# Edge-record scatter paced by four rotating completion semaphores, and the source sweep's one-hot step row moved to PSUM

A Trainium2 kernel in raw Bass, reviewed for correctness before it was run.

## The reference

~~~python
import numpy as np
import jax
import jax.numpy as jnp
def _softmax(x, axis=-1):
    return jax.nn.softmax(x, axis=axis)
def _gelu(x):
    return jax.nn.gelu(x, approximate=True)
def _silu(x):
    return jax.nn.silu(x)
def _sigmoid(x):
    return jax.nn.sigmoid(x)
def _layernorm(x, axis=-1, eps=1e-05):
    m = jnp.mean(x, axis=axis, keepdims=True)
    v = jnp.var(x, axis=axis, keepdims=True)
    return (x - m) / jnp.sqrt(v + eps)
def _scatter_add(tgt, idx, src, axis=0):
    return tgt.at[idx].add(src)
def _segment_sum(src, seg, n):
    return jax.ops.segment_sum(src, seg, n)
kernel_name = 'mk_gnn_resnorm_d4_gnn_r8_49c298'
def setup_inputs(seed: int=0):
    np.random.seed(seed)
    _w = jnp.asarray
    def _rec_inputs():
        import jax
        import jax.numpy as jnp
        _gk = jax.random.key(seed)
        x = -0.0005121 + 1.001 * jax.random.normal(jax.random.fold_in(_gk, 1), (12500, 32), jnp.float32)
        _s = jax.random.randint(jax.random.fold_in(_gk, 2), (200000,), 0, 12500, jnp.int32)
        _d = jax.random.randint(jax.random.fold_in(_gk, 3), (200000,), 0, 12500, jnp.int32)
        _loop = jnp.arange(12500, dtype=jnp.int32)
        src = jnp.concatenate([_s, _d, _loop])
        dst = jnp.concatenate([_d, _s, _loop])
        _o = jnp.argsort(dst, stable=True)
        src = src[_o]
        dst = dst[_o]
        edge_attr_32 = -8.16379e-05 + 0.999858 * jax.random.normal(jax.random.fold_in(_gk, 12), (412500, 32), jnp.float32)
        edge_weight = jax.random.uniform(jax.random.fold_in(_gk, 14), (412500,), jnp.float32, 0.0, 1)
        return (x, src, dst, edge_attr_32, edge_weight)
    x, src, dst, edge_attr_32, edge_weight = _rec_inputs()
    def _L0_gnn_setup():
        import jax, jax.numpy as jnp
        import numpy as np
        N_NODES = 12500
        N_EDGES = 200000
        D_FEAT = 32
        key = jax.random.key(seed)
        k1, k2, k3 = jax.random.split(key, 3)
        features = jax.random.normal(k1, (N_NODES, D_FEAT), dtype=jnp.float32)
        src = jax.random.randint(k2, (N_EDGES,), 0, N_NODES, dtype=jnp.int64)
        dst = jax.random.randint(k3, (N_EDGES,), 0, N_NODES, dtype=jnp.int64)
        return {'features': features, 'src': src, 'dst': dst}
    _L0_gnn_all = _L0_gnn_setup()
    _L0_gnn_in = {k: v for k, v in _L0_gnn_all.items() if k in ()}
    del _L0_gnn_all
    def _L1_gnn_setup():
        import jax, jax.numpy as jnp
        import numpy as np
        N_NODES = 12500
        N_EDGES = 400000
        D = 32
        N_LAYERS = 5
        def _gine_layer(x, edge_attr, src, dst, eps_l, W1_l, b1_l, W2_l, b2_l, n_nodes):
            msg = jax.nn.relu(x[src] + edge_attr)
            agg = jax.ops.segment_sum(msg, dst, num_segments=n_nodes)
            h = (1.0 + eps_l) * x + agg
            h = jax.nn.relu(h @ W1_l.T + b1_l)
            return h @ W2_l.T + b2_l
        key = jax.random.key(seed)
        ks = jax.random.split(key, 8)
        x = jax.random.normal(ks[0], (N_NODES, D), dtype=jnp.float32)
        edge_attr = jax.random.normal(ks[1], (N_EDGES, D), dtype=jnp.float32)
        edge_index = jax.random.randint(ks[2], (2, N_EDGES), 0, N_NODES, dtype=jnp.int64)
        eps = jnp.zeros((N_LAYERS,), dtype=jnp.float32)
        scale = 1.0 / np.sqrt(D)
        W1 = jax.random.normal(ks[3], (N_LAYERS, D, D), dtype=jnp.float32) * scale
        b1 = jax.random.normal(ks[4], (N_LAYERS, D), dtype=jnp.float32) * scale
        W2 = jax.random.normal(ks[5], (N_LAYERS, D, D), dtype=jnp.float32) * scale
        b2 = jax.random.normal(ks[6], (N_LAYERS, D), dtype=jnp.float32) * scale
        return {'x': x, 'edge_attr': edge_attr, 'eps': eps, 'W1': W1, 'b1': b1, 'W2': W2, 'b2': b2, 'edge_index': edge_index}
    _L1_gnn_all = _L1_gnn_setup()
    _L1_gnn_in = {k: v for k, v in _L1_gnn_all.items() if k in ('eps', 'W1', 'b1', 'W2', 'b2')}
    del _L1_gnn_all
    def _L2_gnn_setup():
        import jax, jax.numpy as jnp
        import numpy as np
        N_NODES = 12500
        N_EDGES = 200000
        F_IN = 32
        F_OUT = 32
        key = jax.random.key(seed)
        kx, kr, kc, kv, kw = jax.random.split(key, 5)
        x = jax.random.normal(kx, (N_NODES, F_IN), dtype=jnp.float32)
        rows = jnp.sort(jax.random.randint(kr, (N_EDGES,), 0, N_NODES, dtype=jnp.int64))
        cols = jax.random.randint(kc, (N_EDGES,), 0, N_NODES, dtype=jnp.int64)
        vals = jax.random.uniform(kv, (N_EDGES,), dtype=jnp.float32)
        weight = jax.random.normal(kw, (F_IN, F_OUT), dtype=jnp.float32) / np.sqrt(F_IN)
        return {'x': x, 'rows': rows, 'cols': cols, 'vals': vals, 'weight': weight}
    _L2_gnn_all = _L2_gnn_setup()
    _L2_gnn_in = {k: v for k, v in _L2_gnn_all.items() if k in ('weight',)}
    del _L2_gnn_all
    def _L3_gnn_setup():
        import jax, jax.numpy as jnp
        import numpy as np
        N_NODES = 12500
        N_EDGES = 250000
        C = 32
        key = jax.random.key(seed)
        k1, k2, k3, k4 = jax.random.split(key, 4)
        x = jax.random.normal(k1, (N_NODES, C), dtype=jnp.float32)
        edge_index = jax.random.randint(k2, (2, N_EDGES), 0, N_NODES, dtype=jnp.int64)
        initrange = 0.1
        w_src = jax.random.uniform(k3, (C,), dtype=jnp.float32, minval=-initrange, maxval=initrange)
        w_tgt = jax.random.uniform(k4, (C,), dtype=jnp.float32, minval=-initrange, maxval=initrange)
        gate_bias = jnp.zeros((1,), dtype=jnp.float32)
        return {'x': x, 'edge_index': edge_index, 'w_src': w_src, 'w_tgt': w_tgt, 'gate_bias': gate_bias}
    _L3_gnn_all = _L3_gnn_setup()
    _L3_gnn_in = {k: v for k, v in _L3_gnn_all.items() if k in ('w_src', 'w_tgt', 'gate_bias')}
    del _L3_gnn_all
    return {'x': x, 'src': src, 'dst': dst, 'edge_attr_32': edge_attr_32, 'edge_weight': edge_weight, 'L1_gnn_eps': _L1_gnn_in['eps'], 'L1_gnn_W1': _L1_gnn_in['W1'], 'L1_gnn_b1': _L1_gnn_in['b1'], 'L1_gnn_W2': _L1_gnn_in['W2'], 'L1_gnn_b2': _L1_gnn_in['b2'], 'L2_gnn_weight': _L2_gnn_in['weight'], 'L3_gnn_w_src': _L3_gnn_in['w_src'], 'L3_gnn_w_tgt': _L3_gnn_in['w_tgt'], 'L3_gnn_gate_bias': _L3_gnn_in['gate_bias']}
def reference(x, src, dst, edge_attr_32, edge_weight, L1_gnn_eps, L1_gnn_W1, L1_gnn_b1, L1_gnn_W2, L1_gnn_b2, L2_gnn_weight, L3_gnn_w_src, L3_gnn_w_tgt, L3_gnn_gate_bias):
    import jax
    import jax.numpy as jnp
    def _L0_gnn_ref(features, src, dst):
        import jax, jax.numpy as jnp
        import numpy as np
        N_NODES = 12500
        N_EDGES = 200000
        D_FEAT = 32
        messages = features[src]
        h = jax.ops.segment_sum(messages, dst, num_segments=N_NODES)
        return h
    def _L1_gnn_ref(x, edge_attr, eps, W1, b1, W2, b2, edge_index):
        import jax, jax.numpy as jnp
        import numpy as np
        N_NODES = 12500
        N_EDGES = 400000
        D = 32
        N_LAYERS = 5
        def _gine_layer(x, edge_attr, src, dst, eps_l, W1_l, b1_l, W2_l, b2_l, n_nodes):
            msg = jax.nn.relu(x[src] + edge_attr)
            agg = jax.ops.segment_sum(msg, dst, num_segments=n_nodes)
            h = (1.0 + eps_l) * x + agg
            h = jax.nn.relu(h @ W1_l.T + b1_l)
            return h @ W2_l.T + b2_l
        src = edge_index[0]
        dst = edge_index[1]
        n_nodes = x.shape[0]
        out = x
        for l in range(N_LAYERS):
            out = jax.nn.relu(_gine_layer(x, edge_attr, src, dst, eps[l], W1[l], b1[l], W2[l], b2[l], n_nodes))
        return out
    def _L2_gnn_ref(x, rows, cols, vals, weight):
        import jax, jax.numpy as jnp
        import numpy as np
        N_NODES = 12500
        N_EDGES = 200000
        F_IN = 32
        F_OUT = 32
        gathered = x[cols] * vals[:, None]
        z = jax.ops.segment_sum(gathered, rows, num_segments=x.shape[0])
        return z @ weight
    def _L3_gnn_ref(x, edge_index, w_src, w_tgt, gate_bias):
        import jax, jax.numpy as jnp
        import numpy as np
        N_NODES = 12500
        N_EDGES = 250000
        C = 32
        N = x.shape[0]
        src = edge_index[0]
        dst = edge_index[1]
        ones = jnp.ones(src.shape[0], dtype=x.dtype)
        deg = jax.ops.segment_sum(ones, src, num_segments=N)
        deg_inv_sqrt = jnp.where(deg > 0, deg ** (-0.5), 0.0)
        norm = deg_inv_sqrt[src] * deg_inv_sqrt[dst]
        x_j = x[src]
        x_i = x[dst]
        gate = jax.nn.sigmoid(x_j @ w_src + x_i @ w_tgt + gate_bias[0])
        msg = (norm * gate)[:, None] * x_j
        out = jax.ops.segment_sum(msg, dst, num_segments=N)
        return out
    edge_index = jnp.stack([src, dst])
    x = _layernorm(x + _L0_gnn_ref(x, src, dst), axis=-1)
    x = _layernorm(x + _L1_gnn_ref(x, edge_attr_32, L1_gnn_eps, L1_gnn_W1, L1_gnn_b1, L1_gnn_W2, L1_gnn_b2, edge_index), axis=-1)
    x = _layernorm(x + _L2_gnn_ref(x, src, dst, edge_weight, L2_gnn_weight), axis=-1)
    x = _layernorm(x + _L3_gnn_ref(x, edge_index, L3_gnn_w_src, L3_gnn_w_tgt, L3_gnn_gate_bias), axis=-1)
    return x
_drawn_inputs = setup_inputs
def setup_inputs(seed=0):
    import zlib
    import numpy as np
    out = dict(_drawn_inputs(seed))
    spreads = {'L1_gnn_eps': (0.0, 0.8)}
    factors = {'L1_gnn_b1': 8.0, 'L1_gnn_b2': 2.786, 'L3_gnn_w_src': 8.0, 'L3_gnn_w_tgt': 8.0}
    for name, (base, spread) in spreads.items():
        noise = np.random.default_rng([zlib.crc32(name.encode()), seed]).standard_normal(out[name].shape)
        drawn = base * np.exp(spread * noise) if base else spread * noise
        out[name] = jnp.asarray(drawn.astype(out[name].dtype))
    for name, factor in factors.items():
        out[name] = (out[name] * factor).astype(out[name].dtype)
    return out
~~~

## The kernel before

This version passed the check below.

Parts that the change does not touch are left out, as marked.

~~~python
from contextlib import ExitStack
import concourse.bass as bass
from concourse import mybir
F32 = mybir.dt.float32
BF16 = mybir.dt.bfloat16
F8 = mybir.dt.float8e4
I32 = mybir.dt.int32
ALU = mybir.AluOpType
ACT = mybir.ActivationFunctionType
X = mybir.AxisListType.X
P = 128
D = 32
G = 62
EC = P * G
HB = 98
NP = HB * P
BG = 14
BPC = HB // BG
SBG = 10
SBPC = -(-HB // SBG)
ROWS = P * HB
REC = D + 1
WIN = 256
YA = D + 1
BANK = 512
EPS = 1e-5
TILE = 125
QUAD = 4
FILLS = 16
RUN = 8
SPANS = ((0, 16), (16, 32), (32, 48), (48, 62))
BATCH = 8
class Chunk:
    def __init__(self, turn, slot):
        self.turn, self.slot = turn, slot
        self.number = 2 * turn + slot
class Block:
    layout = (BPC, BG)
    def __init__(self, turn, place):
        self.turn, self.place = turn, place
        self.per_chunk, self.n = self.layout
        self.per_turn = 2 * self.per_chunk
        self.number = self.per_turn * turn + place
        self.chunk = 2 * turn + place // self.per_chunk
        self.par = place // self.per_chunk
        self.b = place % self.per_chunk
        self.slot = place % 2
# ... lines 48 to 51 left out
    def ahead(self, k):
        past, place = divmod(self.place + k, self.per_turn)
        return type(self)(self.turn + past, place)
class SourceBlock(Block):
    layout = (SBPC, SBG)
def build_program(nc, x, src, dst, edge_attr, edge_weight, eps, w1, b1, w2, b2, w_lin, w_src, w_tgt,
                  gate_bias, out):
    N = x.shape[0]
    E = src.shape[0]
    L = eps.shape[0]
    NCH = -(-E // EC)
    TURNS = NCH // 2
    BLOCKS = NCH * BPC
    SBLOCKS = NCH * SBPC
    FULL = (NCH - 1) * EC
    LAST_P = (E - FULL) // G
    LAST_G = (E - FULL) % G
    NT = NP + 2 * P
    QUADS = E // (QUAD * TILE)
    TILES = QUAD * QUADS
    REST = N - (P - 1) * HB
    assert NCH % 2 == 0 and x.shape[1] == D and 0 < REST <= HB
    assert 96 <= LAST_P < P - 1 and LAST_G > 0 and E % (QUAD * TILE) == 0
    slot_dram = [nc.dram_tensor(f"slot_table{c}", (ROWS + EC, REC), F32, kind="Internal").ap() for c in range(NCH)]
    row_dram = nc.dram_tensor("row_table", (NCH, 2, HB, P), BF16, kind="Internal").ap()
    near_dram = nc.dram_tensor("source_marks", (NCH, P, HB * P // 2), BF16, kind="Internal").ap()
    far_dram = nc.dram_tensor("target_marks", (NCH, BPC, P, BG * P), BF16, kind="Internal").ap()
    w_dram = nc.dram_tensor("slot_weight", (NCH, P, HB), F32, kind="Internal").ap()
    x2p_dram = nc.dram_tensor("x2_parts", (NT, 3 * D), BF16, kind="Internal").ap()
    bp_dram = nc.dram_tensor("target_parts", (NT, 4), BF16, kind="Internal").ap()
    t_dram = nc.dram_tensor("node_table", (NT, D), F32, kind="Internal").ap()
    y_dram = nc.dram_tensor("gated_table", (NT, D + 2), F32, kind="Internal").ap()
    z_dram = nc.dram_tensor("sum_table", (NT, REC), F32, kind="Internal").ap()
    with ExitStack() as ctx:
        def sb(name, shape, dt=F32, scope=ctx):
            return scope.enter_context(nc.sbuf_tensor(name, shape, dt))
        def sem(name):
            return ctx.enter_context(nc.semaphore(name))
        banks = ctx.enter_context(nc.psum_tensor("banks", [P, 8, BANK], F32))
# ... lines 91 to 200 left out
        class GeneralRoom:
            def __init__(self, words):
                at = [0]
                def take(n, dt=F32):
                    at[0] += n
                    piece = words[0:TILE, at[0] - n:at[0]]
                    return piece if dt is F32 else piece.bitcast(dt)
                self.ends = take(2 * QUAD, I32).rearrange("p (a j) -> p a j", a=2)
                self.attr = take(QUAD * D).rearrange("p (j f) -> p j f", f=D)
# ... lines 210 to 223 left out
        def far(bank, first, n):
            return banks[:, bank, first:first + n].bitcast(BF16).rearrange("p (h t) -> p h t", t=2)
        words_of = lambda tile: tile[:, :, :].rearrange("p h t -> p (h t)").bitcast(F32)
        far_d = far(5, 0, WIN)
        groups = [range(h, min(h + 4, HB)) for h in range(0, HB, 4)]
        made, numbered, edges_in, x_in, cleared = (sem("made"), sem("numbered"), sem("edges_in"),
                                                   sem("x_in"), sem("cleared"))
        lows_made, lows_turned, base_made, base_spread, digits_made = (
            sem("lows_made"), sem("lows_turned"), sem("base_made"), sem("base_spread"), sem("digits_made"))
        hot_h_made, grouped, group_copied, prefixed, prefix_copied = (
            sem("hot_h_made"), sem("grouped"), sem("group_copied"), sem("prefixed"), sem("prefix_copied"))
        ranked, moved_made, moved_done, lodl_made, rows_turned, rows_copied = (
            sem("ranked"), sem("moved_made"), sem("moved_done"), sem("lodl_made"), sem("rows_turned"),
            sem("rows_copied"))
        rows_out = [sem(f"rows_out{s}") for s in (0, 1)]
        recs_in = [sem(f"recs_in{s}") for s in (0, 1)]
        slots_zeroed = [sem(f"slots_zeroed{s}") for s in (0, 1)]
        scattered = [sem(f"scattered{s}") for s in (0, 1)]
        staged, spent = sem("staged"), sem("spent")
        worst_made, worst_summed, flagged = sem("worst_made"), sem("worst_summed"), sem("flagged")
        hot_t_made = [sem(f"hot_t_made{q}") for q in range(4)]
        hot_d_made = [sem(f"hot_d_made{q}") for q in range(4)]
        gathered = [sem(f"gathered{q}") for q in range(4)]
        taken = [sem(f"taken{q}") for q in range(4)]
        first_made = {q: sem(f"first_made{q}") for q in (1, 2, 3)}
        rest_made = {q: sem(f"rest_made{q}") for q in (1, 2, 3)}
        second_made = {q: sem(f"second_made{q}") for q in (1, 2, 3)}
        msg_made = {q: sem(f"msg_made{q}") for q in (1, 2, 3)}
        summed = [sem(f"summed{q}") for q in range(4)]
        added = {q: sem(f"added{q}") for q in (0, 1, 3)}
        near_kept, near_out = sem("near_kept"), sem("near_out")
        far_kept, far_out = sem("far_kept"), [sem(f"far_out{s}") for s in (0, 1)]
        lo_in = [sem(f"lo_in{r}") for r in range(SBPC)]
# ... lines 257 to 275 left out
        stored = [sem(f"stored{q}") for q in range(4)]
        deg_made, deg_rooted = sem("deg_made"), sem("deg_rooted")
        ends_in, extra_in = lo_in[0:4], lo_in[4]
        rows_got = [[hot_t_made[j] for j in range(QUAD)], [hot_d_made[j] for j in range(QUAD)]]
        ends_got = rec_back[0:QUAD]
        tile_out = [dl_in[0:QUAD], [taken[j] for j in range(QUAD)]]
        keys_made, keys_turned = lo_in[5:7]
        same_made, tile_sum, totals_made = rec_back[4:7]
        tiles_done, z_zeroed, z_back = dl_in[4:7]
        gate_in, gate_out = chunk_in[0]
        quads_done = chunk_in[1][0]
        gen_ready = w_copied
        before_used, parts_made, passed = sem("before_used"), sem("parts_made"), sem("passed")
        def tables_zeroed(j):
            return 16 + 16 * min(BATCH * (j + 1), NCH - 2)
        def wait_alone(eng, semaphore, value):
            eng.wait_ge(semaphore, value)
            eng.sem_inc(passed, 1)
        def chunks(eng, first=0):
            with eng.Fori(first, TURNS - 1) as i:
                for slot in (0, 1):
                    yield Chunk(i, slot), False
            for slot in (0, 1):
                yield Chunk(TURNS - 1, slot), slot == 1
        def sweep(eng):
            with eng.Fori(0, TURNS - 1) as i:
                for place in range(14):
                    yield Block(i, place), 14
            for place in range(14):
                yield Block(TURNS - 1, place), 13 - place
        def source_sweep(eng):
            with eng.Fori(0, TURNS - 1) as i:
                for place in range(2 * SBPC):
                    yield SourceBlock(i, place), 2 * SBPC
            for place in range(2 * SBPC):
                yield SourceBlock(TURNS - 1, place), 2 * SBPC - 1 - place
        def straight():
            for n in range(BLOCKS):
                yield Block(n // 14, n % 14), BLOCKS - 1 - n
        def window_base(eng, entry):
            reg = eng.alloc_register(nc.get_next_instruction_name() + "_base")
            eng.load([reg], windows[0:1, bass.ds(entry, 1)])
            return eng.snap(reg, donate=True, min_val=0, max_val=NP)
        def fast_or_general(eng, fast, general):
            eng.wait_ge(flagged, 1)
            irregular = eng.value_load(flag[0:1, 0:1], min_val=0, max_val=1)
            with eng.If(irregular < 1):
                fast()
            with eng.Else():
                general()
        def node_view(table, cols):
            return table[0:NP, cols].rearrange("(l h) f -> l h f", h=HB)
        row = lambda v: v.rearrange("(a n) -> a n", a=1)
        last_layer = L - 1
# ... lines 330 to 332 left out
        def _(sp):
# ... lines 334 to 344 left out
                sp.dma_start(dst_n[p:p + 1, NCH - 1, :], row(dst[E - G:E])).then_inc(edges_in, 16)
            def zero_slots(number, zeroed):
                sp.dma_start(slot_dram[number][0:ROWS, :].rearrange(
                    "(p r) q -> p (r q)", p=P).rearrange("p (a w) -> p a w", a=BG),
                    zeros[:, :].unsqueeze(1).to_broadcast([P, BG, BG * REC // 2])
                ).then_inc(zeroed, 16)
            def zero_batch(j):
                sp.wait_ge(slots_zeroed[0], tables_zeroed(j - 1))
                for number in range(2 + BATCH * j, min(2 + BATCH * (j + 1), NCH)):
                    zero_slots(number, slots_zeroed[0])
            def load_recs(c):
                for k, (first, end) in enumerate(SPANS):
                    if c.turn and end < G:
                        sp.wait_ge(spent, (len(SPANS) - 1) * (c.number - 2) + k + 1)
                    elif c.turn:
                        sp.wait_ge(scattered[c.slot], 16 * G * c.turn)
                    sp.dma_start(recs[:, c.slot, first:end, 0:D],
                                 edge_attr[bass.ds(c.number * EC, EC), :].rearrange(
                                     "(p g) f -> p g f", g=G)[:, first:end, :]).then_inc(recs_in[c.slot], 16)
                sp.dma_start(w_now[:, c.slot, :],
                             edge_weight[bass.ds(c.number * EC, EC)].rearrange("(p g) -> p g", g=G)
                             ).then_inc(recs_in[c.slot], 16)
            def load_last_recs(c):
                mid_row = FULL + LAST_P * G
                sp.dma_start(recs[0:LAST_P, c.slot, :, 0:D],
                             edge_attr[FULL:mid_row, :].rearrange("(p g) f -> p g f", g=G)
                             ).then_inc(recs_in[c.slot], 16)
                sp.dma_start(recs[LAST_P:LAST_P + 1, c.slot, 0:LAST_G, 0:D],
                             edge_attr[mid_row:E, :].rearrange("(p g) f -> p g f", p=1)
                             ).then_inc(recs_in[c.slot], 16)
                sp.dma_start(w_now[0:LAST_P, c.slot, :],
# ... lines 376 to 384 left out
            sp.dma_start(xs[P - 1:P, 0:REST, :], x[(P - 1) * HB:N, :].rearrange("(l h) f -> l h f", h=REST)
                         ).then_inc(x_in, 16)
            sp.dma_start(x2p_dram[NP:NT, :].rearrange("(a p) q -> p a q", p=P),
                         zeros[:, 0:3 * D].bitcast(BF16).rearrange("p (a q) -> p a q", a=2)
                         ).then_inc(nodes_zeroed, 16)
            with nc.allow_non_contiguous_dma(reason="rows of four"):
                sp.dma_start(bp_dram[NP:NT, :].rearrange("(a p) q -> p a q", p=P),
                             zeros[:, 0:4].bitcast(BF16).rearrange("p (a q) -> p a q", a=2)
                             ).then_inc(nodes_zeroed, 16)
            zero_batch(0)
            for number in range(2, NCH):
                c = Chunk(number // 2, number % 2)
                if number < NCH - 1:
                    load_recs(c)
                else:
                    sp.wait_ge(scattered[c.slot], 16 * G * c.turn)
                    load_last_recs(c)
                if BATCH * (number - 1) + 2 < NCH:
                    zero_batch(number - 1)
            sp.wait_ge(nodes_zeroed, 32)
            def load_params(layer):
                room = rooms[layer]
                if layer == 1:
                    sp.wait_ge(params_cleared[1], 2)
                    for q in range(4):
                        d = slice(q * D, (q + 1) * D)
                        sp.dma_start(room.w1_row[d, d], w1[last_layer, :, :]).then_inc(params_in[1], 16)
                        sp.dma_start(room.w2_row[d, d], w2[last_layer, :, :]).then_inc(params_in[1], 16)
                        sp.dma_start(room.b1_col[d, :], b1[last_layer, :].rearrange("(n a) -> n a", a=1)
                                     ).then_inc(params_in[1], 16)
                    sp.dma_start(room.b2_all, b2[last_layer:last_layer + 1, :].to_broadcast([P, D])
# ... lines 416 to 433 left out
            def load_dl(blk):
                sp.dma_start(dl_bc[:, blk.across],
                             row_dram[bass.ds(blk.chunk, 1), 1, blk.h0:blk.h0 + BG, :]
                             .rearrange("c h r -> c (h r)").to_broadcast([P, BG * P])
                             ).then_inc(dl_in[blk.b], 16)
            def load_near(blk):
                sp.dma_start(near3[:, halves(blk)], near_dram[bass.ds(blk.chunk, 1), :, halves(blk)].rearrange(
                    "c p s -> (c p) s")).then_inc(lo_in[blk.b], 16)
            def load_far(blk):
                sp.dma_start(dl_bc[:, blk.across],
                             far_dram[bass.ds(blk.chunk, 1), blk.b, :, :].rearrange("c p s -> (c p) s")
                             ).then_inc(dl_in[blk.b], 16)
            def load_chunk(q, chunk, par):
                base = window_base(sp, chunk + 1)
                if q == 0:
                    sp.dma_start(x_win[:, par, :, :], x2p_dram[bass.ds(base, WIN), :].rearrange(
                        "(a p) f -> p a f", p=P)).then_inc(chunk_in[0][par], 16)
                    sp.dma_start(w_chunk[:, par, :], w_dram[bass.ds(chunk, 1), :, :].rearrange(
                        "c p h -> (c p) h")).then_inc(chunk_in[0][par], 16)
                else:
                    with nc.allow_non_contiguous_dma(reason="rows of four"):
                        sp.dma_start(b_win[:, par, :, :], bp_dram[bass.ds(base, WIN), :].rearrange(
                            "(a p) f -> p a f", p=P)).then_inc(chunk_in[1][par], 16)
            def fast():
                load_params(1)
# ... lines 459 to 535 left out
        def _(pool):
# ... lines 537 to 547 left out
            for tile, pattern, base, mult in (
                    (part_col[:, 0:1], [[0, 1]], 0, 1), (part_col[:, 1:2], [[0, 1]], 1, 1),
                    (part_col[:, 2:3], [[0, 1]], 1 + P, 1), (iota_h[:, :, :], [[1, HB], [0, 2]], 0, 0),
                    (iota_r[:, :, :], [[1, P], [0, 2]], 0, 0), (iota_d[:, :, :], [[1, WIN], [0, 2]], 1, 0), (edge_no[:, :], [[1, G]], 0, G)):
                pool.iota(tile, pattern=pattern, base=base, channel_multiplier=mult,
                          allow_small_or_imprecise_dtypes=True).then_inc(numbered, 1)
            def scatter_chunk(c, loads):
                pool.wait_ge(ranked, c.number + 1)
                pool.wait_ge(recs_in[c.slot], 16 * (len(SPANS) + 1) * c.turn + 16 * loads)
                if c.turn == 0:
                    pool.wait_ge(slots_zeroed[c.slot], 16)
                else:
                    pool.wait_ge(slots_zeroed[0], tables_zeroed((c.number - 2) // BATCH))
                pool.tensor_copy(idx_now[:, c.slot, :], idx[:, c.number, :]).then_inc(staged, 1)
                pool.tensor_copy(recs[:, c.slot, :, D], w_now[:, c.slot, :]).then_inc(staged, 1)
                pool.wait_ge(staged, 2 * c.number + 2)
                for g in range(G):
                    pool.indirect_dma_start(
                        out=slot_dram[c.number], out_offset=bass.IndirectOffsetOnAxis(ap=idx_now[:, c.slot, g:g + 1], axis=0),
                        in_=recs[:, c.slot, g, :], in_offset=None).then_inc(scattered[c.slot], 16)
                    if g % RUN == RUN - 1:
                        pool.wait_ge(scattered[c.slot], 16 * (G * c.turn + g + 1))
                    if g + 1 in (16, 32, 48):
                        pool.sem_inc(spent, 1)
            for number in range(NCH):
                scatter_chunk(Chunk(number // 2, number % 2), 4 if number == NCH - 1 else len(SPANS) + 1)
            for slot in (0, 1):
                pool.wait_ge(scattered[slot], 16 * G * TURNS)
            def fast():
                pool.wait_ge(flagged, 1)
            def general():
                pool.affine_select(out=gen.lower, in_=ones[0:TILE, 0:TILE], compare_op=ALU.is_gt, fill=0.0,
                                   base=0, pattern=[[-1, TILE]], channel_multiplier=1).then_inc(gen_ready, 1)
                pool.iota(gen.dump, pattern=[[0, 1]], base=NP, channel_multiplier=1,
                          allow_small_or_imprecise_dtypes=True).then_inc(gen_ready, 1)
                for layer in range(4):
                    table = general_tables[layer]
                    cols = table.shape[1]
                    half, past = layer // 2, 16 * QUADS * (layer % 2)
                    if layer:
                        pool.wait_ge(stored[layer - 1], 48 if layer == 3 else 16)
                    pool.wait_ge(z_zeroed, 16 * (layer + 1))
                    with pool.Fori(0, QUADS) as t:
                        wait_alone(pool, ends_in[layer], 32 * t + 32)
                        for j in range(QUAD):
                            near = 1 if layer == 2 else 0
                            pool.indirect_dma_start(
                                out=gen.got[:, 0:cols], out_offset=None, in_=table,
                                in_offset=bass.IndirectOffsetOnAxis(ap=gen.ends[:, near, j:j + 1], axis=0)
                            ).then_inc(rows_got[half][j], 16)
                            if layer == 3:
                                pool.indirect_dma_start(
                                    out=gen.got2[:, 0:cols], out_offset=None, in_=table,
                                    in_offset=bass.IndirectOffsetOnAxis(ap=gen.ends[:, 1, j:j + 1], axis=0)
                                ).then_inc(ends_got[j], 16)
                            wait_alone(pool, totals_made, QUAD * t + (TILES * layer + j + 1))
                            pool.indirect_dma_start(
                                out=z_dram, out_offset=bass.IndirectOffsetOnAxis(ap=gen.target, axis=0),
                                in_=gen.totals, in_offset=None, compute_op=ALU.add).then_inc(tile_out[half][j], 16)
                            wait_alone(pool, tile_out[half][j], 16 * t + (past + 16))
                        pool.sem_inc(quads_done, 1)
                    pool.sem_inc(tiles_done, 1)
            fast_or_general(pool, fast, general)
        across = lambda v: v.unsqueeze(2).to_broadcast([P, HB, D])
        along = lambda v: v.unsqueeze(1).to_broadcast([P, HB, D])
        @block.vector
        def _(dve):
# ... lines 615 to 718 left out
            def nodes(layer, sums, fast):
# ... lines 720 to 788 left out
                if layer == 2:
# ... lines 790 to 798 left out
                    dve.drain()
                    v.tensor_scalar(room.b, room.b, room.bias, None, ALU.add)
                    dve.drain()
                    if fast:
                        v.tensor_copy(room.b_left, room.b)
                        v.memset(room.b_parts, 0.0)
                        v.memset(agg3[:, :], 0.0)
                        dve.drain()
                        split(lambda q: parts3[:, :, q, 0:D], room.hs)
                        split(lambda q: parts3[:, :, q, D], room.a)
                        split(lambda q: room.b_parts[:, :, q], room.b_left)
                dve.drain().then_inc(ready[layer], 1)
            def make_hot_d(q, blk, hot):
                dve.wait_ge(summed[q], blk.number + 1)
                half = blk.n // 2
                ids = lodl[:, bass.ds(blk.chunk, 1), HB + blk.h0:HB + blk.h0 + blk.n].rearrange(
                    "p c (a t) -> p (c a) t", t=2)
                steps = far_d if q == 1 else iota_d[:, :, :]
                v.tensor_tensor(hot[:, blk.slot, 0:half], ids.unsqueeze(2).to_broadcast([P, half, WIN, 2]),
                                steps.unsqueeze(1).to_broadcast([P, half, WIN, 2]), ALU.is_equal
                                ).then_inc(hot_d_made[q], 1)
            def make_hot_t(q, blk):
                dve.wait_ge(lo_in[blk.b], 16 * blk.chunk + (16 + 16 * NCH * q))
                dve.wait_ge(gathered[q], blk.number + 1)
                if q == 1:
                    dve.wait_ge(near_kept, blk.number + 1)
                v.tensor_scalar(hot_t[:, blk.slot, 0:blk.n * P], lo_bc[:, blk.across], part_col[:, 0:1], None,
                                ALU.is_equal).then_inc(hot_t_made[q], 1)
            def make_hot_td(q, blk):
                dve.wait_ge(dl_in[blk.b], 16 * blk.chunk + (16 + 16 * NCH * (q - 2)))
                dve.wait_ge(gathered[q], blk.number + 1)
                dve.wait_ge(far_kept, 2 * blk.number + 2)
                for k in (0, 1):
                    v.tensor_scalar(hot_td[:, blk.slot, k, :], dl_bc[:, blk.across], part_col[:, 1 + k:2 + k], None,
                                    ALU.is_equal).then_inc(hot_t_made[q], 1)
            def add_sums(q, table, before_chunk, par, seen):
                dve.wait_ge(summed[q], seen)
                base = window_base(dve, before_chunk)
                dve.drain()
                nodes_of = table[0:3 * D, bass.ds(base, WIN)]
                v.tensor_tensor(nodes_of, nodes_of, banks[0:3 * D, 6 + par, 0:WIN], ALU.add).then_inc(added[q], 1)
            def start_sweep(q):
                if q != 2:
                    dve.sem_inc(added[q], 1)
            def sum_sources():
                start_sweep(0)
                first = SourceBlock(0, 0)
                make_hot_t(0, first)
                make_hot_t(0, first.ahead(1))
                for blk, more in source_sweep(dve):
                    if more >= 2:
                        make_hot_t(0, blk.ahead(2))
                    make_hot_d(0, blk, hot_d)
                    if blk.b == 1:
                        add_sums(0, agg, blk.chunk, 1 - blk.par, blk.number + 1)
                add_sums(0, agg, NCH, 1, SBLOCKS + 2)
                dve.drain().then_inc(added[0], 1)
            def sum_edges():
                start_sweep(1)
                v.tensor_copy(banks[:, 5, 0:WIN], words_of(iota_d))
                dve.drain()
                def take(blk):
                    dve.wait_ge(gathered[1], blk.number + 3)
                    dve.wait_ge(rec_back[blk.b], 16 * blk.chunk + 16)
                    v.tensor_tensor(total[:, blk.slot], banks[:, blk.slot, 0:BG * D].rearrange(
                        "p (g f) -> p g f", f=D), rec_in[:, blk.b, :, 0:D], ALU.add).then_inc(taken[1], 1)
# ... lines 865 to 868 left out
                for blk, more in sweep(dve):
# ... lines 870 to 878 left out
                    if blk.b == 1:
                        add_sums(1, agg, blk.chunk, 1 - blk.par, blk.number + 1)
                    dve.wait_ge(second_made[1], blk.number + 1)
                    v.tensor_tensor(part(2), left[:, blk.slot], part(1), ALU.subtract).then_inc(msg_made[1], 1)
                add_sums(1, agg, NCH, 1, BLOCKS + 2)
                dve.drain().then_inc(added[1], 1)
            def sum_targets():
                def take(blk):
                    dve.wait_ge(gathered[2], blk.number + 3)
                    dve.wait_ge(chunk_in[0][blk.par], 32 * blk.turn + 32)
                    v.tensor_tensor(total3[:, blk.slot], banks[:, 7, 0:BG * D].rearrange("p (g f) -> p g f", f=D),
                                    w_chunk[:, blk.par, blk.h0:blk.h0 + BG].unsqueeze(2).to_broadcast([P, BG, D]),
# ... lines 891 to 913 left out
            def make_hot_s(blk):
# ... lines 915 to 919 left out
                v.tensor_scalar(msg_z[:, blk.slot, :, D],
                                lodl[:, bass.ds(blk.chunk, 1), HB + blk.h0:HB + blk.h0 + BG].rearrange(
                                    "p c g -> p (c g)"), 0.5, None, ALU.is_ge).then_inc(hot_d_made[2], 1)
            def sum_gated():
                start_sweep(3)
# ... lines 925 to 955 left out
            def fast():
                dve.wait_ge(moved_done, NCH + 1)
                for slot in (0, 1):
                    dve.wait_ge(rows_out[slot], 16 * (TURNS + 1))
                dve.wait_ge(x_in, 32)
                v.tensor_copy(room01.hs, xs[:, :, :])
# ... lines 962 to 973 left out
            def general():
                dve.wait_ge(moved_done, NCH + 1)
                for slot in (0, 1):
                    dve.wait_ge(rows_out[slot], 16 * (TURNS + 1))
                dve.wait_ge(x_in, 32)
                dve.wait_ge(gen_ready, 2)
# ... lines 980 to 1031 left out
        def _(act):
# ... lines 1033 to 1051 left out
            def copy_moved(c):
# ... lines 1053 to 1055 left out
                act.wait_ge(rows_turned, c.number + 1)
                act.wait_ge(rows_out[c.slot], 16 * c.turn + 16)
                s.copy(rows_now[:, c.slot, :], banks[0:HB, 6, 0:2 * P]).then_inc(rows_copied, 1)
                act.wait_ge(rows_copied, c.number + 2)
# ... lines 1060 to 1067 left out
            for slot in (0, 1):
                act.wait_ge(rows_out[slot], 16 * (TURNS + 1))
            def root(layer):
                act.wait_ge(centred[layer], 1)
                s.activation(stat[:, :], stat[:, :], ACT.Sqrt, bias=eps_col[:, :], scale=1.0 / D
                             ).then_inc(rooted[layer], 1)
            def nodes(layer):
# ... lines 1075 to 1086 left out
                if layer == 1:
                    copy_rows(0)
                    for g in range(len(groups)):
# ... lines 1090 to 1092 left out
                        if g >= 2:
                            act.wait_ge(projected[1], g - 1)
                        m = len(groups[g]) * D
                        s.activation(room.inner2[0:m, g % 2, :], banks[0:m, 2 + g % 2, 0:P], ACT.Relu,
                                     bias=room.b1_col[0:m, :]).then_inc(rectified, 1)
                root(layer)
            def load_lo(blk):
                act.dma_start(lo_bc[:, blk.across],
                              row_dram[bass.ds(blk.chunk, 1), 0, blk.hs, :]
                              .rearrange("c h r -> c (h r)").to_broadcast([P, blk.n * P])
                              ).then_inc(lo_in[blk.b], 16)
            def load_rec(blk):
                act.dma_start(rec_in[:, blk.b, :, :].rearrange("p g q -> p (g q)"),
                              slot_dram[blk.chunk][0:ROWS, :]
                              .rearrange("(p h) q -> p h q", h=HB)[:, blk.h0:blk.h0 + BG, :]
                              .rearrange("p g q -> p (g q)")).then_inc(rec_back[blk.b], 16)
# ... lines 1109 to 1120 left out
            def sum_edges():
                def make_first(blk):
                    act.wait_ge(taken[1], blk.number + 1)
                    act.wait_ge(summed[1], blk.number + 1)
                    s.activation(msg[:, blk.slot, :, 0:D], total[:, blk.slot], ACT.Relu).then_inc(first_made[1], 1)
                def keep_weight(blk):
                    if blk.b == 0:
                        act.wait_ge(w_out[blk.par], 16 * blk.turn + 16)
                    s.copy(w_col[:, blk.par, blk.h0:blk.h0 + BG], rec_in[:, blk.b, :, D]).then_inc(w_copied, 1)
                    act.wait_ge(w_copied, blk.number + 1)
                    if blk.b == BPC - 1:
                        act.dma_start(w_dram[bass.ds(blk.chunk, 1), :, :].rearrange("c p h -> (c p) h"),
                                      w_col[:, blk.par, :]).then_inc(w_out[blk.par], 16)
                def load(blk):
                    if blk.b == 0:
                        act.wait_ge(scattered[blk.par], 16 * G * blk.turn + 16 * G)
                    load_rec(blk)
                    load_lo(blk)
                def keep_near(blk):
                    act.wait_ge(hot_t_made[1], blk.number + 1)
                    if blk.number:
                        act.wait_ge(near_out, 16 * blk.number)
                    s.copy(near_now[:, :].bitcast(F8), hot_t[:, blk.slot, :], saturate=False).then_inc(near_kept, 1)
                    act.wait_ge(near_kept, blk.number + 3)
                    act.dma_start(near_dram[bass.ds(blk.chunk, 1), :, halves(blk)].rearrange("c p s -> (c p) s"),
                                  near_now[:, :]).then_inc(near_out, 16)
                first = Block(0, 0)
                for k in range(BPC):
                    load(first.ahead(k))
                keep_near(first)
                make_first(first)
# ... lines 1152 to 1163 left out
                for slot in (0, 1):
                    act.wait_ge(w_out[slot], 16 * (TURNS + 1))
            def sum_targets():
                def make_first(blk):
# ... lines 1168 to 1170 left out
                def keep_far(blk):
                    act.wait_ge(hot_t_made[2], 2 * blk.number + 2)
                    act.wait_ge(far_out[blk.slot], 16 * blk.per_chunk * blk.turn + 16 * (blk.place // 2) + 16)
                    act.sem_inc(passed, 1)
                    for k in (0, 1):
                        s.copy(far_now[:, blk.slot, k * (BG * P // 2):(k + 1) * (BG * P // 2)].bitcast(F8),
                               hot_td[:, blk.slot, k, :], saturate=False).then_inc(far_kept, 1)
                    act.wait_ge(far_kept, 2 * blk.number + 6)
                    act.dma_start(far_dram[bass.ds(blk.chunk, 1), blk.b, :, :].rearrange("c p s -> (c p) s"),
                                  far_now[:, blk.slot, :]).then_inc(far_out[blk.slot], 16)
                first = Block(0, 0)
# ... lines 1182 to 1234 left out
        def _(pe):
# ... lines 1236 to 1292 left out
            def nodes(layer):
# ... lines 1294 to 1301 left out
                pe.wait_ge(inner_made[layer], 1)
                def turn(g):
                    blocks = groups[g]
                    t.transpose(banks[0:len(blocks) * D, g % 2, 0:P],
# ... lines 1306 to 1340 left out
            def sum_block(q, blk, rows, hot):
                pe.wait_ge(hot_d_made[q], blk.number + 1)
                if blk.b == 0:
                    pe.wait_ge(added[q], blk.chunk + 1)
                for g in range(blk.n):
                    mm = t.matmul(banks[0:3 * D, 6 + blk.par, 0:WIN], rows[:, blk.slot, g, :],
# ... lines 1347 to 1382 left out
            def sum_targets():
# ... lines 1384 to 1387 left out
                def gather(blk):
                    pe.wait_ge(hot_t_made[2], 2 * blk.number + 2)
                    pe.wait_ge(chunk_in[0][blk.par], 32 * blk.turn + 32)
                    for g in range(BG):
                        for k in (0, 1):
# ... lines 1393 to 1416 left out
            def sum_gated():
                def gather(blk):
                    pe.wait_ge(lo_in[blk.b], 16 * blk.chunk + (16 + 32 * NCH))
                    pe.wait_ge(chunk_in[1][blk.par], 16 * blk.turn + 16)
                    wait_alone(pe, dl_in[blk.b], 16 * blk.chunk + (16 + 16 * NCH))
                    for g in range(BG):
                        at = 36 * g
# ... lines 1424 to 1471 left out
_INS = ["x", "src", "dst", "edge_attr_32", "edge_weight", "L1_gnn_eps", "L1_gnn_W1", "L1_gnn_b1",
        "L1_gnn_W2", "L1_gnn_b2", "L2_gnn_weight", "L3_gnn_w_src", "L3_gnn_w_tgt", "L3_gnn_gate_bias"]
def kernel(**inputs):
# ... lines 1475 to 1479 left out
    for name in _INS:
        a = np.ascontiguousarray(inputs[name])
        arrays[name] = a
        args.append(nc.dram_tensor(name, a.shape, mybir.dt.from_np(a.dtype), kind="ExternalInput").ap())
    n, d = inputs["x"].shape
    args.append(nc.dram_tensor("out", (n, d), F32, kind="ExternalOutput").ap())
# ... lines 1486 to 1489 left out
~~~

## The change

The scatter of edge records into the slot tables used to issue eight indirect DMAs and then wait for all of them. It now rotates over four semaphores, and each DMA waits only for the previous one on its own lane, so about four stay in flight all the time. The loader, the edge sweep and the end of the Pool phase wait for each lane's share of the chunks they need. The source sweep also compares against a copy of `iota_d` in PSUM bank 5, as the edge sweep already does, so that VectorE's compare has only one SBUF input while GpSimd is busy scattering.

~~~diff
--- before.py
+++ after.py
@@ -26,9 +26,9 @@
 EPS = 1e-5
 TILE = 125
 QUAD = 4
 FILLS = 16
-RUN = 8
+LANES = 4
 SPANS = ((0, 16), (16, 32), (32, 48), (48, 62))
 BATCH = 8
 class Chunk:
     def __init__(self, turn, slot):
@@ -237,9 +237,9 @@
             sem("rows_copied"))
         rows_out = [sem(f"rows_out{s}") for s in (0, 1)]
         recs_in = [sem(f"recs_in{s}") for s in (0, 1)]
         slots_zeroed = [sem(f"slots_zeroed{s}") for s in (0, 1)]
-        scattered = [sem(f"scattered{s}") for s in (0, 1)]
+        scattered = [sem(f"scattered{k}") for k in range(LANES)]
         staged, spent = sem("staged"), sem("spent")
         worst_made, worst_summed, flagged = sem("worst_made"), sem("worst_summed"), sem("flagged")
         hot_t_made = [sem(f"hot_t_made{q}") for q in range(4)]
         hot_d_made = [sem(f"hot_d_made{q}") for q in range(4)]
@@ -287,8 +287,13 @@
         gen_ready = w_copied
         before_used, parts_made, passed = sem("before_used"), sem("parts_made"), sem("passed")
         def tables_zeroed(j):
             return 16 + 16 * min(BATCH * (j + 1), NCH - 2)
+        def landed(k, chunks, more=0):
+            return 16 * (chunks * len(range(k, G, LANES)) + more)
+        def wait_scattered(eng, chunks):
+            for k in range(LANES):
+                eng.wait_ge(scattered[k], landed(k, chunks))
         def wait_alone(eng, semaphore, value):
             eng.wait_ge(semaphore, value)
             eng.sem_inc(passed, 1)
         def chunks(eng, first=0):
@@ -356,9 +361,9 @@
                 for k, (first, end) in enumerate(SPANS):
                     if c.turn and end < G:
                         sp.wait_ge(spent, (len(SPANS) - 1) * (c.number - 2) + k + 1)
                     elif c.turn:
-                        sp.wait_ge(scattered[c.slot], 16 * G * c.turn)
+                        wait_scattered(sp, c.number - 1)
                     sp.dma_start(recs[:, c.slot, first:end, 0:D],
                                  edge_attr[bass.ds(c.number * EC, EC), :].rearrange(
                                      "(p g) f -> p g f", g=G)[:, first:end, :]).then_inc(recs_in[c.slot], 16)
                 sp.dma_start(w_now[:, c.slot, :],
@@ -396,9 +401,9 @@
                 c = Chunk(number // 2, number % 2)
                 if number < NCH - 1:
                     load_recs(c)
                 else:
-                    sp.wait_ge(scattered[c.slot], 16 * G * c.turn)
+                    wait_scattered(sp, c.number - 1)
                     load_last_recs(c)
                 if BATCH * (number - 1) + 2 < NCH:
                     zero_batch(number - 1)
             sp.wait_ge(nodes_zeroed, 32)
@@ -561,19 +566,19 @@
                 pool.tensor_copy(idx_now[:, c.slot, :], idx[:, c.number, :]).then_inc(staged, 1)
                 pool.tensor_copy(recs[:, c.slot, :, D], w_now[:, c.slot, :]).then_inc(staged, 1)
                 pool.wait_ge(staged, 2 * c.number + 2)
                 for g in range(G):
+                    lane = g % LANES
+                    if c.number or g >= LANES:
+                        pool.wait_ge(scattered[lane], landed(lane, c.number, g // LANES))
+                    if g - (LANES - 1) in (16, 32, 48):
+                        pool.sem_inc(spent, 1)
                     pool.indirect_dma_start(
                         out=slot_dram[c.number], out_offset=bass.IndirectOffsetOnAxis(ap=idx_now[:, c.slot, g:g + 1], axis=0),
-                        in_=recs[:, c.slot, g, :], in_offset=None).then_inc(scattered[c.slot], 16)
-                    if g % RUN == RUN - 1:
-                        pool.wait_ge(scattered[c.slot], 16 * (G * c.turn + g + 1))
-                    if g + 1 in (16, 32, 48):
-                        pool.sem_inc(spent, 1)
+                        in_=recs[:, c.slot, g, :], in_offset=None).then_inc(scattered[lane], 16)
             for number in range(NCH):
                 scatter_chunk(Chunk(number // 2, number % 2), 4 if number == NCH - 1 else len(SPANS) + 1)
-            for slot in (0, 1):
-                pool.wait_ge(scattered[slot], 16 * G * TURNS)
+            wait_scattered(pool, NCH)
             def fast():
                 pool.wait_ge(flagged, 1)
             def general():
                 pool.affine_select(out=gen.lower, in_=ones[0:TILE, 0:TILE], compare_op=ALU.is_gt, fill=0.0,
@@ -812,9 +817,9 @@
                 dve.wait_ge(summed[q], blk.number + 1)
                 half = blk.n // 2
                 ids = lodl[:, bass.ds(blk.chunk, 1), HB + blk.h0:HB + blk.h0 + blk.n].rearrange(
                     "p c (a t) -> p (c a) t", t=2)
-                steps = far_d if q == 1 else iota_d[:, :, :]
+                steps = iota_d[:, :, :] if q == 3 else far_d
                 v.tensor_tensor(hot[:, blk.slot, 0:half], ids.unsqueeze(2).to_broadcast([P, half, WIN, 2]),
                                 steps.unsqueeze(1).to_broadcast([P, half, WIN, 2]), ALU.is_equal
                                 ).then_inc(hot_d_made[q], 1)
             def make_hot_t(q, blk):
@@ -841,8 +846,10 @@
                 if q != 2:
                     dve.sem_inc(added[q], 1)
             def sum_sources():
                 start_sweep(0)
+                v.tensor_copy(banks[:, 5, 0:WIN], words_of(iota_d))
+                dve.drain()
                 first = SourceBlock(0, 0)
                 make_hot_t(0, first)
                 make_hot_t(0, first.ahead(1))
                 for blk, more in source_sweep(dve):
@@ -1132,9 +1139,9 @@
                         act.dma_start(w_dram[bass.ds(blk.chunk, 1), :, :].rearrange("c p h -> (c p) h"),
                                       w_col[:, blk.par, :]).then_inc(w_out[blk.par], 16)
                 def load(blk):
                     if blk.b == 0:
-                        act.wait_ge(scattered[blk.par], 16 * G * blk.turn + 16 * G)
+                        wait_scattered(act, blk.chunk + 1)
                     load_rec(blk)
                     load_lo(blk)
                 def keep_near(blk):
                     act.wait_ge(hot_t_made[1], blk.number + 1)
~~~

## The check

The check is the build for the chip, then a run in the instruction-level simulator with its race detector on. The run must end, and the outputs must be finite and agree with the reference within bounds. The ways it can end:

A. it passes
B. a data race: two accesses to the same memory (SBUF, PSUM or DRAM) that nothing orders, a PSUM bank conflict among them
C. a semaphore race: a wait that different increments can meet, or an increment or clear that is not ordered with a wait and can change what the wait sees
D. deadlock or hang: instructions wait on each other for ever, whether the build finds the cycle, the simulator stops, or the run times out
E. NaN or inf turns up in an output or on the way
F. wrong values: finite, but they differ from the reference by more than the check allows
G. a read of memory that was never written or still holds another tile's data, or an access out of bounds
H. the build refuses the kernel: no space, an operand or instruction that the hardware rules do not allow, or a check of the builder such as low-precision accumulation
I. the chip stops the program with an error

## The review, before the run

**Lane counts.** With `G = 62` and `LANES = 4`, `len(range(k, G, LANES))` is 16, 16, 15 and 15, which sums to 62. Before DMA `g` of chunk `c`, its lane has seen `c` full shares plus `g // LANES` DMAs. That is exactly `landed(lane, c.number, g // LANES)`. Only the first four DMAs of chunk 0 skip the wait. No wait asks for more than was issued, so Pool cannot block itself. The final values are 13312 and 12480, below the old 25792.

**Ambiguous waits.** Each lane has at most one DMA in flight, so a multiple of 16 identifies one DMA. The Trainium skill's DMA page asks for one semaphore per in-flight transfer, and the new form is stricter than the old one. SP and ACT use `wait_ge` while later increments continue. The old `spent` and `scattered` waits already worked that way.

**Reuse of `recs`.** `g - (LANES - 1) in (16, 32, 48)` fires at g = 19, 35 and 51, after that trip's wait. At g = 19, the waits at g = 16 to 19 have covered 0..12, 1..13, 2..14 and 3..15 on their lanes. All of 0..15 has therefore landed before SP reloads span (0, 16). The other two spans work the same way. There are still three increments per chunk, matching `(len(SPANS) - 1) * (c.number - 2) + k + 1`.

The last span, `w_now` and the last chunk use `wait_scattered(sp, c.number - 1)`. This covers chunks 0 to c−2, and c−2 is the previous user of the slot. Pool's rewrites of `idx_now` and of column D come after chunk c−1's lane waits, which already cover c−2.

**Deadlock.** SP waits for chunk c−2, whose loads it issued earlier. In `scatter_chunk` Pool needs only lane completions, its own `staged` copies, `recs_in`, `ranked` and `slots_zeroed`. No cycle appears.

**Readers.** `wait_scattered(act, blk.chunk + 1)` covers every DMA of chunks 0 to `blk.chunk` before `load_rec`. It evaluates to `16 * ((chunk + 1) * 16)` or `* 15`. Here `blk.chunk` is a plain Python integer, since `load_rec` indexes the list `slot_dram` with it, so these are constants. The four waits in a row on ACT are like the three that DVE already has in `make_hot_td`.

**Concurrent scatters.** Up to eight DMAs into one `slot_dram` table were unordered before, and now about four are. Pairs across the old run boundary (g = 7 and 8) are newly unordered. This is safe if destination rows are unique. The `ROWS + EC` table size suggests that, and the old runs already relied on it.

**Bank 5.** `steps = iota_d[:, :, :] if q == 3 else far_d` changes q = 0. A q = 2 call would also change, but that sweep shows `make_hot_s` incrementing `hot_d_made[2]`, and no `make_hot_d(2, ...)` is visible. The row is written by `v.tensor_copy(banks[:, 5, 0:WIN], words_of(iota_d))` and a drain, the same sequence as in `sum_edges`.

The copy follows `moved_done`, `rows_out` and the `flagged` wait, so setup results in PSUM have been consumed. PE waits for the last `hot_d_made[0]` before it can leave `sum_sources`, so later writers follow DVE's last read. `sum_edges` copies the row again. The step row has the same bits, so the values do not change.

**Least trusted place.** The q = 0 gather on PE is not shown. Five groups of 96 columns fit in a bank, so ten groups need two banks. Two slots then need four banks, beside the sums in 6 and 7. Banks 0 to 3 are the natural choice. If the gather reached bank 5, the Trainium skill's PSUM page says PE and DVE on one bank and quadrant collide. `SBG = 10` makes that unlikely, since 14 groups would have needed three banks per slot.

**Resources.** Two more semaphores are allocated. The general path aliases many semaphores, so the budget may be tight. A leftover use of `scattered` in unshown code is possible, but every visible use has been converted.

**Numerics and shapes.** No data path changes, and `far_d` has the same `[P, WIN, 2]` shape as `iota_d`.

Chances: A 73%, B 9%, C 4%, D 4%, E 1%, F 3%, G 1%, H 4%, I 1%.

Forecast: A

## The result

The version passed the check. It also gave the right result on a Trainium2 chip.

## An earlier try

An earlier version of this change produced NaN or inf:

~~~text
NonfiniteError: banks has 875 nan elements, 0.19073486328125%
~~~

From that version to this one:

~~~diff
--- before.py
+++ after.py
@@ -856,18 +856,20 @@
                     if more >= 2:
                         make_hot_t(0, blk.ahead(2))
                     make_hot_d(0, blk, hot_d)
                     if blk.b == 1:
                         add_sums(0, agg, blk.chunk, 1 - blk.par, blk.number + 1)
                 add_sums(0, agg, NCH, 1, SBLOCKS + 2)
                 dve.drain().then_inc(added[0], 1)
             def sum_edges():
                 start_sweep(1)
+                v.tensor_copy(banks[:, 5, 0:WIN], words_of(iota_d))
+                dve.drain()
                 def take(blk):
                     dve.wait_ge(gathered[1], blk.number + 3)
                     dve.wait_ge(rec_back[blk.b], 16 * blk.chunk + 16)
                     v.tensor_tensor(total[:, blk.slot], banks[:, blk.slot, 0:BG * D].rearrange(
                         "p (g f) -> p g f", f=D), rec_in[:, blk.b, :, 0:D], ALU.add).then_inc(taken[1], 1)
                 first = Block(0, 0)
                 make_hot_t(1, first)
                 make_hot_t(1, first.ahead(1))
                 take(first)
~~~

## Which parts matter

Each of these was run through the same check:

- the change without its part at lines 845 to 1136 (from `first = SourceBlock(0, 0)`) of the kernel before: read memory that it had not written, or went out of bounds ("RuntimeError: Attempt to read data for psum tensor banks (id: 1) accessed memory that's partially uninitialized")

## Why

**Lane counts.** `G = 62` over four lanes gives shares of 16, 16, 15 and 15. Pool waits for `landed(lane, c.number, g // LANES)` before it issues DMA `g`. That is every earlier DMA on the lane, in this chunk and in all chunks before it, so a lane never has two DMAs in flight. The Trainium skill's page on DMA bandwidth and descriptors warns that two DMAs in flight on one semaphore can fill each other's count, and this layout avoids that. No wait of Pool inside a chunk asks for more than Pool has already issued.

**Reloading `recs`.** Pool raises `spent` when `g - (LANES - 1) in (16, 32, 48)`, after that trip's wait. At g = 19 the last four waits have covered g = 0 to 15, so SP may overwrite span (0, 16). Keeping the old test `g + 1 in (16, 32, 48)` would raise it at g = 15, when the newest lane wait covers only g = 11, and SP could overwrite records still being read (not run). For the last span SP uses `wait_scattered(sp, c.number - 1)`, which includes chunk c−2, the slot's previous user. One chunk fewer would leave that span's reload unordered with that user's last DMAs (not run).

**ACT's wait.** `wait_scattered(act, blk.chunk + 1)` covers all four lanes for chunks 0 to `blk.chunk`. The old form would be wrong twice. It would watch one lane only, and its last value of 25792 lies above the 13312 that lane 0 or 1 ever reaches (the case on its own was not run).

**Bank 5, first copy.** `make_hot_d` for q = 0 now reads `far_d`. The run without the part from `first = SourceBlock(0, 0)` stopped on a PSUM read that was "partially uninitialized". The copy at the head of `sum_sources` is therefore what gives this row its contents. That part also holds the ACT wait, but this error concerns PSUM.

**Bank 5, second copy.** The earlier try lacked the copy in `sum_edges` and failed with "banks has 875 nan elements, 0.19073486328125%". The count and percentage imply 458752 elements, which is 128 × 7 × 512. That is the shape `[P, half, WIN, 2]` with `half = 14 // 2 = 7`. A source block would have a `half` of at most 5, and q = 3 reads `iota_d`. The failing read is therefore most likely `make_hot_d(1, ...)`.

875 is also 7 × 125, so about 125 of the row's 65536 bf16 values were NaN, repeated by the broadcast. Ordinary fp32 results over the whole row, with evenly spread low halves, would give about 127 when reread as bf16 pairs. Something between the two sweeps thus most likely wrote normal fp32 data over the row. The first copy alone is not enough, and each of the two sweeps that read the row has to fill it for itself.

**Copy and reads.** The copy writes fp32 words through `words_of(iota_d)`, which suits the PSUM rule of 4-byte writes. Its values are pairs of 1 to 256, finite as fp32. `dve.drain()` stands between the write and the same engine's reads. The compare takes only `far_d` from PSUM, within the limit of one PSUM tensor input.

**Not settled.** Which instruction writes bank 5 between the sweeps is in lines left out. That the q = 0 gather stays out of bank 5, and that no call reaches `make_hot_d` with q = 2 on a stale row, rest on the pass and not on code shown. The same holds for unique scatter rows, on which about four unordered DMAs rely. No run isolates the lane rotation.

## On a chip

The version gave the right result on a Trainium2 chip, so its values are not in doubt from that run. No timing is shown, so whether four lanes or the PSUM step row make it faster stays open. The Trainium skill's SBUF page gives a possible reason for the step row: a VectorE instruction with two SBUF inputs contends with a GpSimd instruction that reads SBUF. The same page reports a probe in which `tensor_tensor` did not stall DMA, so the gain for this scatter is not settled by it.

## The review in hindsight

The forecast was right. The deciding steps were the lane shares of 16, 16, 15 and 15, the check that at g = 19 "All of 0..15 has therefore landed", and the finding that the copy and drain precede the new reads of bank 5.

One point that the review left out concerns bank 5. The review says "`sum_edges` copies the row again. The step row has the same bits, so the values do not change." Both sentences hold, but they do not say whether the second copy is needed. The earlier try shows that it is essential, because the row does not survive from one sweep to the next. The review had come close with "later writers follow DVE's last read": later writers of that bank are exactly why the row must be filled again. What it asked was whether a writer could disturb the reads of q = 0, not whether the contents had to last until q = 1.

Its least trusted place, the q = 0 gather reaching bank 5, turned out harmless; the pass closes it.

## What to carry to other kernels

When a constant row is moved into a PSUM bank, check two spans: that it is written before the first sweep that reads it, and that it is filled again before each later sweep if anything can write over it in between. Here a missing first fill read unwritten PSUM, and a missing refill gave NaN, most likely other results reread as bf16. When one completion semaphore is split into lanes, recompute every waiter's share, and move any early "buffer is free" signal to the trip at which all lanes have passed the span. The element count in a tool message, factored against operand shapes, can point to the failing read.
